# A change to a kernel

A Trainium2 kernel in raw Bass. Each change is traced through the code before it is run; then its result is given, and at the end why.

## The inputs

From the reference program:

~~~python
kernel_name = 'mk_lm_tower_d2_tok_ids768_r4_0ce7c9'
~~~

The reference program's inputs, by name, type and shape:

~~~text
x: int32 [4, 1024]
L0_tok_weight: float32 [192, 50257]
L0_attn_W_qkv: float32 [12, 16, 48]
L0_attn_b_qkv: float32 [12, 48]
L0_attn_W_out: float32 [192, 192]
L0_attn_b_out: float32 [192]
L0_ffn_router_w: float32 [192, 8]
L0_ffn_router_b: float32 [8]
L0_ffn_w1: float32 [8, 192, 512]
L0_ffn_w2: float32 [8, 192, 512]
L0_ffn_w3: float32 [8, 512, 192]
L1_attn_w_qkv: float32 [576, 192]
L1_attn_b_qkv: float32 [576]
L1_attn_w_proj: float32 [192, 192]
L1_attn_b_proj: float32 [192]
L1_attn_projection: float32 [64, 16]
L1_ffn_w_router: float32 [8, 192]
L1_ffn_expert_bias: float32 [8]
L1_ffn_Wg: float32 [8, 384, 192]
L1_ffn_Wu: float32 [8, 384, 192]
L1_ffn_Wd: float32 [8, 192, 384]
L1_ffn_sg: float32 [384, 192]
L1_ffn_su: float32 [384, 192]
L1_ffn_sd: float32 [192, 384]
~~~

## The kernel

This version passes the check below. Parts that the changes do not touch are left out, as marked.

~~~python
from contextlib import ExitStack, contextmanager
import numpy as np
import concourse.bass as bass
from concourse import mybir
F32 = mybir.dt.float32
BF16 = mybir.dt.bfloat16
I32 = mybir.dt.int32
U32 = mybir.dt.uint32
ALU = mybir.AluOpType
ACT = mybir.ActivationFunctionType
AX = mybir.AxisListType
P = 128
D = 192
DB = D - P
B, S = 4, 1024
T = B * S
NT = T // P
CT = 4
CHUNK = CT * P
TB = S // P
H, HD = 12, 16
GH = 4
NG = H // GH
GD = GH * HD
E = 8
EPS = 1e-5
SCALE0 = float(D) ** -0.5
# ... lines 28 to 35 stand in the diff
START = 1
CHUNKS = NT // CT
SHARED_IN_CLOSE = 2
SHARED_IN_ROUTE = 4
SHARED_AHEAD = 5
class Semaphores:
# ... lines 42 to 49 left out
    def ahead(self, started=(), from_zero=()):
        self.past, self.stage = self.stage, self.following
        self.following = self.take(started, from_zero)
    def __call__(self, name, start=START):
        return self.by_name[name]
    def make_ready(self, eng):
        for sem in self.waiting:
            eng.sem_inc(sem, START)
# ... lines 58 to 60 left out
def numbered(names, n):
    return [f"{name}{i}" for name in names.split() for i in range(n)]
class Chain:
    def __init__(self, eng, sem, per_turn=0, turn=0):
        self.eng, self.sem, self.base, self.n, self.per_turn = eng, sem, turn * per_turn, 0, per_turn
    def __call__(self, ins):
        self.n += 1
        ins.then_inc(self.sem, 1)
        self.eng.wait_ge(self.sem, START + self.base + self.n)
def sems(new_sem, names):
    return {n: new_sem(n) for n in names.split()}
def layer_norm_stats(nc, dve, link, tiles, stats, mv, var_eps, var_ready):
    dve.nop(nofuse=True)
    for j, tile in enumerate(tiles):
        last = nc.vector.bn_stats(stats[:, j, :], tile)
    link(last)
    dve.nop(nofuse=True)
    for j in range(len(tiles)):
        last = nc.vector.bn_aggr(mv[:, j, :], stats[:, j, :])
# ... lines 80 to 88 left out
        last = nc.vector.tensor_scalar(normed[:, j, :], tile, mv[:, j, 0:1], tmp[:, j:j + 1],
                                       ALU.subtract, ALU.mult)
# ... lines 91 to 101 left out
def max_rows_of(odd):
    return slice(DB, P) if odd else slice(0, DB)
def score_rows_of(odd):
    return slice(0, P) if odd else slice(0, SK + 1)
def load_stack(eng, s, b, g, which, odd):
    stack, order = ((s.q_stack, Q_STACK), (s.k_stack, K_STACK))[which]
    for k, part in enumerate(order):
# ... lines 109 to 119 stand in the diff
        def sb(name, shape, dt=F32):
            return ctx.enter_context(nc.sbuf_tensor("ep_" + name, shape, dt))
        h, v_nat, ps = s.h, s.v_nat, s.psum
        ids = sb("ids", [P, NT], I32)
# ... lines 124 to 131 left out
        std = sb("std", [P, 2, CT])
        tmp = sb("tmp", [P, 2, CT])
        xn = sb("xn", [P, 2, CT, D])
        xt_a = sb("xt_a", [P, 2, CHUNK])
        xt_b = sb("xt_b", [DB + 1, 2, CHUNK])
# ... lines 137 to 145 stand in the diff
        PS_XA, PS_XB, PS_QK, PS_V = 0, 1, 2, 5
        @block.gpsimd
        def _(pool):
            nc.gpsimd.memset(s.ident[:], 0.0).then_inc(m["ep_pool_link"], 1)
            pool.wait_ge(m["ep_pool_link"], START + 1)
# ... lines 151 to 156 stand in the diff
                    if t >= TB:
                        pool.wait_ge(gathered[t % TB], 16 * (t // TB))
                    pool.indirect_dma_start(out=h[:, t, :], out_offset=None, in_=a["table"],
                                            in_offset=bass.IndirectOffsetOnAxis(ap=ids[:, t:t + 1], axis=0)
                                            ).then_inc(gathered[t % TB], 16)
                for r in range(3 if chunk >= 0 else 0):
                    k, u = divmod(chunk, 2)
# ... lines 164 to 169 stand in the diff
            for dst, src in ((w_a[:], a["w0_qk_a"]), (w_b[:], a["w0_qk_b"]), (wv_a[:], a["w0_v"][0:P, :]),
                             (wv_b[:], a["w0_v"][P:D + 1, :]), (bias[:], a["b0_qk"])):
                sp.dma_start(dst, src).then_inc(m["ep_weights"], 16)
            s.semaphores.make_ready(sp)
# ... lines 174 to 179 stand in the diff
                        n = src.stop - src.start
# ... lines 181 to 192 stand in the diff
            for stack in (s.q_stack, s.k_stack):
                nc.vector.memset(stack[MAX_ODD:DB, :, 1::2, :], 0.0)
            def tiles_of(u, k):
                return [h[:, k * TB + (u * CT + j), :] for j in range(CT)]
# ... lines 197 to 201 left out
                layer_norm_stats(nc, dve, link, tiles_of(u, k), stats[:, u], mv[:, u], var_eps[:, u], two["var"][u])
            def normalise(u, k, link):
                dve.wait_ge(two["std"][u], START + k + 1)
                dve.wait_ge(two["xt_ps"][u], START + k)
                layer_norm_apply(nc, link, tiles_of(u, k), xn[:, u], mv[:, u], var_eps[:, u], std[:, u],
                                 tmp[:, u]).then_inc(two["xn"][u], 1)
            def split(u, k, r):
                dve.wait_ge(two["high"][u], START + 3 * k + r + 1)
                dve.wait_ge(two["low"][u], START + 3 * k)
                nc.vector.tensor_tensor(rest[:, u, r, :], full[:, u, r, :], parts[:, u, r, 0, :],
                                        ALU.subtract).then_inc(m["ep_rest"], 1)
                dve.wait_ge(m["ep_rest"], START + 3 * (2 * k + u) + r + 1)
                nc.vector.tensor_copy(parts[:, u, r, 1, :], rest[:, u, r, :]).then_inc(two["middle"][u], 1)
# ... lines 215 to 218 left out
            def step(this, prev, nxt):
# ... lines 220 to 226 left out
                for half in range(2):
                    dve.wait_ge(two["v_ps"][u], START + 2 * k + half + 1)
                    nc.vector.tensor_copy(v_nat[:, bass.ds(k * TB + u * CT + 2 * half, 2), :],
                                          ps[:, PS_V + half, 0:2 * D].rearrange("p (t d) -> p t d", d=D)
                                          ).then_inc(m["ep_v_left"], 1)
# ... lines 232 to 235 left out
        def _(act):
            act.wait_ge(m["ep_weights"], START + 80)
            act.wait_ge(m["ep_ones"], START + 1)
            def root(u, k):
                act.wait_ge(two["var"][u], START + k + 1)
                nc.scalar.activation(std[:, u], var_eps[:, u], ACT.Sqrt).then_inc(two["std"][u], 1)
            def copy_xt(u, k):
                act.wait_ge(two["xt_ps"][u], START + k + 1)
                act.wait_ge(two["v_ps"][u], START + 2 * k)
                nc.scalar.copy(xt_a[:, u, :], ps[:, PS_XA, :]).then_inc(two["xt"][u], 1)
                nc.scalar.copy(xt_b[0:DB, u, :], ps[0:DB, PS_XB, :]).then_inc(two["xt"][u], 1)
            def start():
                root(0, 0)
                copy_xt(0, 0)
            def step(this, prev, nxt):
                u, k = this
# ... lines 252 to 258 stand in the diff
                    if nxt and r == 0:
                        root(*nxt)
                if nxt:
                    copy_xt(*nxt)
            pipeline(act, B, start, step, lambda: None)
        @block.tensor
        def _(pe):
            pe.wait_ge(m["ep_ident"], START + 1)
            pe.wait_ge(m["ep_weights"], START + 80)
            pe.wait_ge(m["ep_ones"], START + 1)
            def transpose(u, k, prev):
                pe.wait_ge(two["xn"][u], START + k + 1)
                if prev:
                    pe.wait_ge(two["xt"][prev[0]], START + 2 * (prev[1] + 1))
# ... lines 273 to 275 left out
                last.then_inc(two["xt_ps"][u], 1)
            def step(this, prev, nxt):
                u, k = this
                pe.wait_ge(two["xt"][u], START + 2 * (k + 1))
                for r in range(3):
                    if prev:
                        pe.wait_ge(two["high"][prev[0]], START + 3 * prev[1] + r + 1)
# ... lines 283 to 287 left out
                for half in range(2):
# ... lines 289 to 294 left out
                    last.then_inc(two["v_ps"][u], 1)
# ... lines 296 to 298 left out
def softmax_attention(nc, a, s):
    with ExitStack() as ctx:
        new_sem = s.semaphores
        def sb(name, shape, dt=F32):
            return ctx.enter_context(nc.sbuf_tensor("sa_" + name, shape, dt))
        ps, v_nat, attn = s.psum, s.v_nat, s.attn
        HALF = 512
        SLOTS = 3
# ... lines 307 to 310 left out
        qst, kst, loaded = s.q_stack, s.k_stack, s.loaded
        v_ext = sb("v_ext", [P, NG, TB, GH, W])
        probs = sb("probs", [P, 2, GH, HALF])
        out_t = sb("out_t", [P, 2, HALF])
        half_max = sb("half_max", [P, NG, GH, TB, 2])
# ... lines 316 to 321 stand in the diff
            return [new_sem(f"sa_{name}{g}") for g in range(NG)]
        max_stored, max_loaded, v_ready = map(per_group, ("max_stored", "max_loaded", "v_ready"))
        scores_done, exp_done, pv_done, max_done = map(per_group, ("scores_done", "exp_done", "pv_done", "max_done"))
# ... lines 325 to 336 stand in the diff
        before = max_units(0, 0, UNITS) + [("rows", 0, 0), ("rows", 0, 1)] + max_units(1, 0, AHEAD * PER)
        def step_units(g, st, last):
            n1, n2 = g + 1, g + 2
            split, tail = [], []
            if st < STEPS - AHEAD:
                if not (last and n1 >= NG):
                    split = max_units(n1 % NG, (AHEAD + st) * PER, (AHEAD + st + 1) * PER)
            elif not (last and n2 >= NG):
                k = st - (STEPS - AHEAD)
                split = max_units(n2 % NG, k * PER, (k + 1) * PER)
            if st == 1 and g > 0:
                tail.append(("out", g - 1, 1))
            if st == TB + 1:
                tail.append(("out", g, 0))
            if st == STEPS - AHEAD + 1 and not (last and n1 >= NG):
                tail += [("rows", n1 % NG, 0), ("rows", n1 % NG, 1)]
            if st == STEPS - 1 and g == NG - 1:
                tail.append(("out", g, 1))
            return split, tail
        def order(last):
            return [u for g in range(NG) for st in range(STEPS) for part in step_units(g, st, last) for u in part]
        RING0 = len(before)
# ... lines 359 to 364 stand in the diff
            body(B - 1, True)
        def uses(b, n):
            return (RING0 + n) % SLOTS, RING // SLOTS * b + (RING0 + n) // SLOTS
        def load_max(sp, g, b):
# ... lines 369 to 371 left out
            for odd, row in enumerate((SK, MAX_ODD)):
                sp.dma_start(qst[row:row + 1, g, odd::2, :], rows[odd]).then_inc(max_loaded[g], 16)
        @block.sync
        def _(sp):
            for g in range(1, NG):
                load_stacks(sp, s, 0, g)
            for dst, src in s.out_loads(a, 0):
                sp.dma_start(dst, src).then_inc(s.out_weights, 16)
            s.semaphores.make_ready(sp)
            for n in (UNITS, UNITS + 1):
                sp.wait_ge(ring_free[n % SLOTS], START + n // SLOTS + 1)
            load_max(sp, 0, 0)
            def sequence(b, last):
                for g in range(NG):
                    if not (last and g == NG - 1):
                        n1, b1 = ((g + 1) % NG, b + (g + 1) // NG)
                        for half in range(2):
                            r, k = uses(b, place[last][("rows", n1, half)])
                            sp.wait_ge(ring_free[r], START + k + 1)
                            sp.nop(nofuse=True)
                        load_max(sp, n1, b1)
# ... lines 393 to 399 stand in the diff
        def _(pool):
            s.semaphores.clear_past()
            nc.gpsimd.memset(v_ext[:], 0.0).then_inc(v_init, 1)
            pool.wait_ge(v_init, START + 1)
            nc.gpsimd.memset(v_ext[:, :, :, :, HD:HD + 1], 1.0).then_inc(v_init, 1)
            pool.wait_ge(v_init, START + 2)
            for odd, row in enumerate((SK, MAX_ODD)):
                nc.gpsimd.memset(kst[row:row + 1, :, odd::2, :], 1.0).then_inc(ones_row, 1)
            pool.wait_ge(ones_row, START + 2)
# ... lines 409 to 424 left out
            with pool.Fori(0, B) as b:
                for g in range(NG):
                    pool.wait_ge(pv_done[g], START + STEPS * b)
                    src = v_nat[:, bass.ds(b * TB, TB), g * GD:(g + 1) * GD]
                    nc.gpsimd.tensor_copy(v_ext[:, g, :, :, 0:HD], src.rearrange("p t (s d) -> p t s d", s=GH)
# ... lines 430 to 440 stand in the diff
                elif kind == "rows":
                    nc.vector.tensor_scalar(max_rows[:, g, unit[2], :], slot[0:HD, 0:P], -1.0, None,
                                            ALU.mult).then_inc(ring_free[r], 1)
                else:
                    half = unit[2]
                    heads = slot.rearrange("p (i s w) -> p i s w", s=GH, w=W)
                    nc.vector.reciprocal(inv[:, half], heads[:, :, :, HD]).then_inc(inv_done, 1)
                    dve.wait_ge(inv_done, START + b * 2 * NG + 2 * g + half + 1)
                    dst = attn[:, bass.ds(b * TB + half * IT, IT), g * GD:(g + 1) * GD]
                    nc.vector.tensor_tensor(dst.rearrange("p i (s d) -> p i s d", s=GH), heads[:, :, :, 0:HD],
                                            inv[:, half].unsqueeze(3).to_broadcast([P, IT, GH, HD]),
                                            ALU.mult).then_inc(ring_free[r], 1)
            def combine(g, turn, n):
                for i in range(n - SLOTS + 1, n + 1):
                    r, k = turn(i)
                    dve.wait_ge(ring_free[r], START + k + 1)
                nc.vector.tensor_tensor(row_max[:, g], half_max[:, g, :, :, 0], half_max[:, g, :, :, 1],
                                        ALU.max).then_inc(max_done[g], 1)
# ... lines 459 to 465 stand in the diff
                          for n, unit in enumerate(units) if unit[0] == "rows"}
                combine_at = {g: min(last_max + SLOTS, place[last][("rows", g, 0)]) for g, last_max in newest.items()}
                for n, unit in enumerate(units):
                    r, k = uses(b, n)
                    for g, last_max in newest.items():
                        if n == combine_at[g]:
# ... lines 472 to 478 stand in the diff
            def exps(b, g, st):
                for pair in range(2):
                    act.wait_ge(scores_done[g], START + 2 * STEPS * b + 2 * st + pair + 1)
                    if pair == 0:
                        if st >= 2:
                            act.wait_ge(pv_done[g], START + STEPS * b + st - 1)
                        elif g > 0:
                            act.wait_ge(pv_done[g - 1], START + STEPS * b + STEPS - 1 + st)
                        else:
# ... lines 488 to 493 stand in the diff
                if k_half >= 2:
                    r, k = uses(b, place[last][("out", g - 1, half)])
                else:
                    r, k = uses(b - 1, place[False][("out", NG - 1, half)])
                act.wait_ge(ring_full[r], START + k + 1)
                nc.scalar.copy(out_t[:, half, :], ps[:, OUT, :]).then_inc(out_copied[half], 1)
            def sequence(b, last):
# ... lines 501 to 511 stand in the diff
            def scores(b, g, st, pair, follows):
                half, kt = st // TB, st % TB
                if pair == 0 and st == 0:
                    pe.wait_ge(loaded[g], START + 16 * LOADS * (b + 1))
# ... lines 516 to 518 left out
                for hd in (2 * pair, 2 * pair + 1):
                    rows = score_rows_of(hd % 2)
                    last = nc.tensor.matmul(ps[:, hd, :], kst[rows, g, hd, kt * P:(kt + 1) * P],
                                            qst[rows, g, hd, half * HALF:(half + 1) * HALF], start=True, stop=True)
                last.then_inc(scores_done[g], 1)
# ... lines 524 to 530 stand in the diff
                                            kst[rows, g, hd, half * 512:(half + 1) * 512], start=True, stop=True)
                elif kind == "rows":
                    heads = row_max[:, g].rearrange("p s t -> p (s t)")
                    last = nc.tensor.transpose(ps[0:HD, 4 + r, 0:P], heads[:, unit[2] * HD:(unit[2] + 1) * HD],
                                               s.ident[:])
                else:
                    half = unit[2]
                    pe.wait_ge(out_copied[half], START + NG * b + g + 1)
# ... lines 539 to 541 left out
                last.then_inc(ring_full[r], 1)
            def times_v(b, g, st):
# ... lines 544 to 546 left out
                if kt == 0:
                    pe.wait_ge(out_copied[1 - half], START + NG * b + g + half)
                pe.wait_ge(exp_done[g], START + 2 * STEPS * b + 2 * st + 2)
                for hd in range(GH):
                    last = nc.tensor.matmul(ps[hd * W:(hd + 1) * W, OUT, :], v_ext[:, g, kt, hd, :],
# ... lines 552 to 558 stand in the diff
                produce(0, unit, n % SLOTS, n // SLOTS)
# ... lines 560 to 566 stand in the diff
                    for st in range(STEPS):
                        split, tail = step_units(g, st, last)
                        final = last and g == NG - 1 and st == STEPS - 1
                        nb, ng, nst = (b, g, st + 1) if st + 1 < STEPS else (b + (g + 1) // NG, (g + 1) % NG, 0)
                        pair, left = 0, list(split)
                        for what in ORDER:
# ... lines 573 to 578 left out
                            else:
                                for unit in left[:2]:
                                    ug = unit[1]
                                    if unit[2:] == (0, 0, 0):
                                        pe.wait_ge(loaded[ug], START + 16 * LOADS * ((b if ug > g else b + 1) + 1))
# ... lines 584 to 592 left out
def close_attention(nc, a, s):
    with ExitStack() as ctx:
        new_sem = s.semaphores
        def sb(name, shape, dt=F32):
            return ctx.enter_context(nc.sbuf_tensor("ca_" + name, shape, dt))
        h, attn, ps = s.h, s.attn, s.psum
        RB = DB + 1
        wo_a, wo_b, wr_a, wr_b = s.wo_a, s.wo_b, s.wr_a, s.wr_b
        rows = sb("rows", [P, 2, CT, D])
# ... lines 602 to 608 left out
        std = sb("std", [P, 2, CT])
        tmp = sb("tmp", [P, 2, CT])
        weights = s.out_weights
        ones, chain = (new_sem("ca_" + n) for n in ("ones", "chain"))
        two = {n: [new_sem(f"ca_{n}{u}") for u in range(2)] for n in
               ("rows", "rows_ps", "rows_act", "out_ps", "var", "std", "x2", "x2_ps", "x2_act", "x2_dve",
                "logits_ps", "logits", "added")}
        block = ctx.enter_context(nc.Block())
        PS_A, PS_B, PS_O, PS_XA, PS_XB, PS_L = 0, 1, 2, 4, 5, 6
        def tiles_of(chunk, first=0, n=CT):
# ... lines 619 to 623 left out
        def _(sp):
# ... lines 625 to 632 left out
        def before(sem, u, k):
            return (sem[1], START + k) if u == 0 else (sem[0], START + k + 1)
        @block.gpsimd
        def _(pool):
# ... lines 637 to 639 left out
                nc.gpsimd.tensor_copy(rows[:, u], attn[:, tiles_of((u, k)), :]).then_inc(two["rows"][u], 1)
# ... lines 641 to 648 left out
        def _(dve):
# ... lines 650 to 673 left out
                layer_norm_stats(nc, dve, link, tiles, stats[:, u], mv[:, u], var_eps[:, u], two["var"][u])
# ... lines 675 to 686 left out
        def _(act):
# ... lines 688 to 709 left out
        def _(pe):
# ... lines 711 to 760 left out
class SharedExpert:
    PARTS = F1 // P
    LOADS = 6
    def __init__(self, a, sb, new_sem, work):
        self.xt = sb("xt", [P, 2, T])
# ... lines 766 to 775 left out
    def units(self, first, last):
# ... lines 777 to 783 left out
def up_loads(tiles, up_a, up_b):
    full, half = tiles
    return [(full[:, 0], up_a[:, 0]), (full[0:DB, 1], up_a[DB:P, 1]), (full[DB:P, 1], up_b[:, 1]),
            (half[DB:P], up_b[:, 0]), (half[0:DB], up_a[0:DB, 1])]
def shared_up(nc, pe, s, n):
    sh, ps = s.shared, s.psum
    chunk, f = divmod(n, sh.PARTS)
    gate, up = (ps[:, bank, :] for bank in sh.banks(n)[:2])
    x = [sh.xt[:, w, chunk * CHUNK:(chunk + 1) * CHUNK] for w in range(2)]
    cols = slice(f * P, (f + 1) * P)
# ... lines 794 to 799 left out
def shared_down(nc, pe, s, n):
    sh, ps = s.shared, s.psum
    chunk, f = divmod(n, sh.PARTS)
# ... lines 803 to 807 left out
        last = nc.tensor.matmul(ps[:, y + j // 2, j % 2 * D:(j % 2 + 1) * D], sh.g[:, n % 2, j * P:(j + 1) * P],
                                sh.down[:, f, :], start=(f == 0 and j % 2 == 0), stop=(f == sh.PARTS - 1),
                                skip_group_check=True)
    last.then_inc(sh.down_done, 1)
def shared_silu(nc, act, s, n):
    sh, ps = s.shared, s.psum
# ... lines 814 to 817 left out
    sh, ps = s.shared, s.psum
# ... lines 819 to 824 left out
    sh, ps = s.shared, s.psum
    y = sh.banks(chunk * sh.PARTS)[2]
    dve.wait_ge(sh.down_done, START + sh.PARTS * (chunk + 1))
    for half in range(2):
# ... lines 829 to 834 left out
def route(nc, a, s, layer, k_top):
    with ExitStack() as ctx:
        new_sem = s.semaphores
        def sb(name, shape, dt=F32):
            return ctx.enter_context(nc.sbuf_tensor(f"ro{layer}_" + name, shape, dt))
        NBLK, KT = blocks_of(k_top), k_top * NT
# ... lines 841 to 843 left out
        ps = s.psum
# ... lines 845 to 854 left out
        scores = sb("scores", [P, NT, E]) if layer == 0 else s.scores
# ... lines 856 to 874 left out
        place = sb("place", [P, KT, E])
# ... lines 876 to 884 left out
        def _(sp):
# ... lines 886 to 891 left out
        def _(pool):
# ... lines 893 to 912 left out
        def _(pe):
# ... lines 914 to 943 left out
        def _(act):
# ... lines 945 to 967 left out
        def _(dve):
# ... lines 969 to 1051 left out
def experts(nc, a, s, layer, k_top, x_tokens, y_rows, out):
    with ExitStack() as ctx:
        new_sem = s.semaphores
        def sb(name, shape, dt=F32):
            return ctx.enter_context(nc.sbuf_tensor(f"ex{layer}_" + name, shape, dt))
# ... lines 1057 to 1060 left out
        ps = s.psum
# ... lines 1062 to 1065 left out
        xt = sb("xt", [P, 2, 2, P])
# ... lines 1067 to 1082 left out
        ahead = s.shared.units(SHARED_IN_ROUTE, SHARED_AHEAD) if layer == 1 else ()
# ... lines 1084 to 1087 left out
        def _(pool):
# ... lines 1089 to 1138 left out
        def _(sp):
# ... lines 1140 to 1168 left out
        def _(act):
# ... lines 1170 to 1192 left out
        def _(dve):
# ... lines 1194 to 1253 left out
            for n in behind:
                shared_product(nc, dve, s, n)
                chunk, f = divmod(n, SharedExpert.PARTS)
# ... lines 1257 to 1267 left out
        def _(pe):
# ... lines 1269 to 1280 left out
            def transpose_x(k):
# ... lines 1282 to 1284 left out
                for u in range(2):
                    for v in range(2):
                        part = 2 * u + v
# ... lines 1288 to 1352 left out
def relu_attention_and_close(nc, a, s, y_rows):
    with ExitStack() as ctx:
        new_sem = s.semaphores
        def sb(name, shape, dt=F32):
            return ctx.enter_context(nc.sbuf_tensor("ra_" + name, shape, dt))
        h, attn, ps, sh = s.h, s.attn, s.psum, s.shared
# ... lines 1359 to 1364 left out
        R = 32
        NORM = float(HD) ** -0.25
        SLOTS = 6
# ... lines 1368 to 1375 left out
        std = sb("std", [P, 2, CT])
        tmp = sb("tmp", [P, 2, CT])
        xn = sb("xn", [P, 2, CT, D])
        xt = sb("xt", [P, 2, 2, CHUNK])
# ... lines 1380 to 1389 left out
        rows = attn[:, 2 * CT:4 * CT, :].rearrange("p (u j) d -> p u j d", u=2)
# ... lines 1391 to 1402 left out
        ones_row, chain2, var2, std2_done, x2_done = (new_sem("rc_" + n) for n in (
            "ones", "chain", "var", "std", "x2"))
        weights, out_weights = s.relu_weights, s.out_weights
# ... lines 1406 to 1409 left out
        ring_full, ring_free = ([new_sem(f"ra_{n}{i}") for i in range(SLOTS)] for n in ("ring_full", "ring_free"))
# ... lines 1411 to 1415 left out
        order = sum(front(0), [])
# ... lines 1417 to 1431 left out
        FEWER = 4
        at, taken = {}, [0] * SLOTS
        for n, unit in enumerate(order + closing):
            slot = n % SLOTS if n < len(order) else (n - len(order)) % FEWER
# ... lines 1436 to 1439 left out
        def full(unit):
# ... lines 1441 to 1444 left out
        def _(sp):
# ... lines 1446 to 1463 left out
        def _(pool):
            def close_experts(c):
                u = c % 2
                pool.wait_ge(landed[u], START + 16 * (c // 2 + 1))
                chunk = slice(c * CT, (c + 1) * CT)
# ... lines 1469 to 1480 left out
        def _(dve):
# ... lines 1482 to 1485 left out
            def close_experts(c):
                dve.wait_ge(landed[c % 2], START + 16)
                chunk = slice(c * CT, (c + 1) * CT)
# ... lines 1489 to 1611 left out
        def _(act):
# ... lines 1613 to 1702 left out
        def _(pe):
# ... lines 1704 to 1714 left out
            def project_qk(c):
                units = [("qk", c, r) for r in range(3)]
# ... lines 1717 to 1729 left out
            def project_v(c):
                units = [("v", c, i) for i in range(2)]
                claim(units)
                even, odd = (ps[:, bank(unit), :] for unit in units)
                for n in range(2):
                    cols = slice(n * D, (n + 1) * D)
# ... lines 1736 to 1773 left out
            def accumulate(c):
# ... lines 1775 to 1783 left out
                for j in range(CT):
                    first, final = u == 0 and j == 0, u == 1 and j == CT - 1
# ... lines 1786 to 1802 left out
            def outputs(c):
# ... lines 1804 to 1829 left out
                transpose_tiles(attn[:, c % 2 * CT:(c % 2 + 1) * CT, :], close_units(c, ["rows"]),
                                (slice(0, P), slice(P, D)))
# ... lines 1832 to 1920 left out
class Stores:
# ... lines 1922 to 1941 left out
    def out_loads(self, a, layer):
        w, router = a[f"w{layer}_out"], a[f"w{layer}_router"]
        low = self.wr_b[DB:P] if layer else self.wr_b[0:DB + 1]
# ... lines 1945 to 1950 left out
        self.slot = sb("slot_f", [P, P])
        self.row_up = sb("row_up", [P, 2 * NT])
        self.lane = sb("lane", [P, 1])
        self.all_ones = sb("all_ones", [P, P])
        self.before_me = sb("before_me", [P, P])
# ... lines 1956 to 1967 stand in the diff
    return ([f"ro{layer}_{n}" for n in ("chain", "shifted", "exps", "chosen", "ranks", "bias", "table_row",
                                        "table")],)
def experts_names(layer):
    names = [f"ex{layer}_{n}" for n in ("x_ps", "xt", "half", "gate_ps", "silu", "up_ps", "g", "g_ps", "g_t", "y_ps",
# ... lines 1972 to 1984 left out
        def sb(name, shape):
            return ctx.enter_context(nc.sbuf_tensor(f"w_e{layer}_{name}", shape, F32))
# ... lines 1987 to 1993 left out
def tower(nc, a, out):
    with ExitStack() as ctx:
        def sb(name, shape, dt=F32):
            return ctx.enter_context(nc.sbuf_tensor(name, shape, dt))
        def scratch(name, shape, dt=F32):
            return nc.dram_tensor(name, shape, dt, kind="Internal").ap()
# ... lines 2000 to 2003 left out
        s.ident = sb("ident", [P, P])
        s.logits = sb("logits", [P, NT, E])
        s.gate = sb("gate", [P, 2, NT])
        s.owner = sb("owner", [P, blocks_of(2)], I32)
# ... lines 2008 to 2013 stand in the diff
        s.router = RouterConstants(sb)
        s.relu_tiles(sb)
        sem = s.semaphores = Semaphores(nc)
        lasting = sem.take(LASTING)
        for n in lasting:
            nc.sync.sem_inc(n, START)
        sem.following = sem.take(*EMBED)
        sem.make_ready(nc.sync)
        nc.all_engine_barrier()
        s.out_weights, s.relu_weights = sem("out_weights"), sem("relu_weights")
        s.loaded = [sem(f"stacks_loaded{g}") for g in range(NG)]
        s.parts_sent = [sem(f"ep_sent{u}") for u in range(2)]
# ... lines 2026 to 2031 stand in the diff
            sem.ahead(*CLOSE)
            softmax_attention(nc, a, s)
        with expert_weights(nc, a, s, 0), nc.sbuf_tensor("x2_0", [P, 2, CT, D], F32) as s.x2:
            sem.ahead(*route_names(0))
            close_attention(nc, a, s)
            sem.ahead(*experts_names(0))
            route(nc, a, s, 0, 1)
            sem.ahead(*RELU)
            experts(nc, a, s, 0, 1, s.x_tokens[0], y_rows[0], out)
        with ExitStack() as layer:
            def shared_sb(name, shape):
                return layer.enter_context(nc.sbuf_tensor("sh_" + name, shape, F32))
# ... lines 2044 to 2053 left out
            sem.ahead(*route_names(1))
# ... lines 2055 to 2062 left out
def _layouts(x, L0_tok_weight, L0_attn_W_qkv, L0_attn_b_qkv, L0_attn_W_out, L0_attn_b_out, L0_ffn_router_w,
# ... lines 2064 to 2067 left out
    def rows_of(w, n):
        full = np.zeros((n * P, w.shape[-1]), f)
# ... lines 2070 to 2072 left out
    for hd in range(H):
        at = slice(hd * HD, (hd + 1) * HD)
# ... lines 2075 to 2080 left out
    for hd in range(H):
# ... lines 2082 to 2126 left out
~~~

## The check

Each version is built for the chip and then run in the instruction-level simulator with its race detector on. The run must end, and the outputs must be finite and agree with the reference within bounds. A version can fail by a data race, a semaphore race, a deadlock, NaN or inf, wrong values, a read of memory that it has not written, or a refusal by the build. The simulator fills memory that was never written with NaN and refuses most reads of bytes that still belong to an earlier tile.

## Change 1, to the kernel above

~~~diff
--- before.py
+++ after.py
@@ -28,8 +28,10 @@
 PARTS = 3
 Q_STACK = (0, 0, 1, 1, 0, 2)
 K_STACK = (0, 1, 0, 1, 2, 0)
+SENDS = 6
 SK = len(Q_STACK) * HD
 MAX_ODD = SK - DB
+LOWEST = -3.0e38
 M_FEAT = 64
 KERNEL_EPS = 0.001
 F0, F1 = 512, 384
@@ -109,11 +111,16 @@
         row = (DB + k * HD) % P if odd else k * HD
         src = s.qk_parts[which, part, bass.ds(b * D + g * GD, GD), :].rearrange("(s u r) t -> u r s t", u=2, r=HD)
         eng.dma_start(stack[row:row + HD, g, odd::2, :], src[odd]).then_inc(s.loaded[g], 16)
-STACK_LOADS = 4 * len(Q_STACK)
+def load_differences(eng, s, b, g):
+    for k, part in enumerate(K_STACK[:DB // HD]):
+        src = s.k_differences[part, bass.ds(b * D + g * GD, GD), :].rearrange("(s u r) t -> u r s t", u=2, r=HD)
+        eng.dma_start(s.d_stack[k * HD:(k + 1) * HD, g, :, :], src[0]).then_inc(s.loaded[g], 16)
+STACK_LOADS = 4 * len(Q_STACK) + DB // HD
 def load_stacks(eng, s, b, g):
     for which in range(2):
         for odd in range(2):
             load_stack(eng, s, b, g, which, odd)
+    load_differences(eng, s, b, g)
 def embed_and_project(nc, a, s):
     with ExitStack() as ctx:
         new_sem = s.semaphores
@@ -137,9 +144,11 @@
         full = sb("full", [P, 2, 3, CHUNK])
         rest = sb("rest", [P, 2, 3, CHUNK])
         parts = s.qk_split
-        m = sems(new_sem, "ep_ids ep_weights ep_ones ep_ident ep_qk_ps ep_v_left ep_link ep_pool_link ep_rest")
+        apart = sb("apart", [P, CHUNK // 2])
+        differences = s.k_split
+        m = sems(new_sem, "ep_ids ep_weights ep_ones ep_ident ep_qk_ps ep_v_left ep_link ep_pool_link ep_rest ep_apart_link")
         two = {n: [new_sem(f"ep_{n}{u}") for u in range(2)] for n in
-               ("var", "std", "xn", "xt_ps", "xt", "v_ps", "high", "middle", "low")}
+               ("var", "std", "xn", "xt_ps", "xt", "v_ps", "high", "middle", "low", "apart")}
         two["sent"] = s.parts_sent
         gathered = [new_sem(f"ep_gathered{t}", start=0) for t in range(TB)]
         block = ctx.enter_context(nc.Block())
@@ -151,6 +160,15 @@
             nc.gpsimd.affine_select(out=s.ident[:], in_=s.ident[:], compare_op=ALU.not_equal, fill=1.0, base=0,
                                     pattern=[[-1, P]], channel_multiplier=1).then_inc(m["ep_ident"], 1)
             pool.wait_ge(m["ep_ids"], START + 16)
+            def take_apart(u, k, link):
+                pool.wait_ge(two["sent"][u], START + 16 * SENDS * k)
+                for r, rows in ((1, slice(0, P)), (2, slice(DB, P))):
+                    near, far = full[rows, u, r, 0:CHUNK // 2], full[rows, u, r, CHUNK // 2:CHUNK]
+                    high, middle = (differences[rows, u, r - 1, part, :] for part in range(2))
+                    link(nc.gpsimd.tensor_tensor(apart[rows], near, far, ALU.subtract))
+                    link(nc.gpsimd.tensor_copy(high, apart[rows]))
+                    nc.gpsimd.tensor_tensor(middle, apart[rows], high, ALU.subtract).then_inc(two["apart"][u], 1)
+                    pool.wait_ge(two["apart"][u], START + 2 * k + r)
             GATHERED_AHEAD = 3
             for chunk in range(-GATHERED_AHEAD, NT // CT):
                 for t in range((chunk + GATHERED_AHEAD) * CT, min((chunk + GATHERED_AHEAD + 1) * CT, NT)):
@@ -164,6 +182,8 @@
                     pool.wait_ge(two["middle"][u], START + 3 * k + r + 1)
                     nc.gpsimd.tensor_tensor(parts[:, u, r, 2, :], rest[:, u, r, :], parts[:, u, r, 1, :],
                                             ALU.subtract).then_inc(two["low"][u], 1)
+                if chunk >= 0:
+                    take_apart(u, k, Chain(pool, m["ep_apart_link"], 4, chunk))
         @block.sync
         def _(sp):
             sp.dma_start(ids[:], a["ids"]).then_inc(m["ep_ids"], 16)
@@ -174,6 +194,7 @@
             for b in range(B):
                 for u in range(2):
                     sp.wait_ge(two["low"][u], START + 3 * (b + 1))
+                    sp.wait_ge(two["apart"][u], START + 2 * (b + 1))
                     cols = slice(u * CHUNK, (u + 1) * CHUNK)
                     for r, (src, which, row) in enumerate(((slice(0, P), 0, 0), (slice(0, P), 1, 0),
                                                            (slice(0, DB), 0, P), (slice(DB, P), 1, P))):
@@ -181,12 +202,19 @@
                         dst = s.qk_parts[which, :, bass.ds(b * D + row, n), cols]
                         sp.dma_start(dst.rearrange("c r t -> r c t"),
                                      parts[src, u, min(r, 2), :, :]).then_inc(two["sent"][u], 16)
+                    cols = slice(u * (CHUNK // 2), (u + 1) * (CHUNK // 2))
+                    for r, (src, row) in enumerate(((slice(0, P), 0), (slice(DB, P), P))):
+                        n = src.stop - src.start
+                        dst = s.k_differences[:, b * D + row:b * D + row + n, cols]
+                        sp.dma_start(dst.rearrange("c r t -> r c t"), differences[src, u, r]).then_inc(two["sent"][u], 16)
                     early = 2 * b + u - 3
                     if early == 0:
                         for w in range(2):
-                            sp.wait_ge(two["sent"][w], START + 64)
+                            sp.wait_ge(two["sent"][w], START + 16 * SENDS)
                     if 0 <= early < 4:
                         load_stack(sp, s, 0, 0, early // 2, early % 2)
+                    if early == 3:
+                        load_differences(sp, s, 0, 0)
         @block.vector
         def _(dve):
             nc.vector.memset(xt_b[DB:DB + 1, :, :], 1.0).then_inc(m["ep_ones"], 1)
@@ -252,7 +280,8 @@
                 for r in range(3):
                     act.wait_ge(m["ep_qk_ps"], START + 3 * (2 * k + u) + r + 1)
                     act.wait_ge(two["middle"][u], START + 3 * k)
-                    act.wait_ge(two["sent"][u], START + 64 * k)
+                    act.wait_ge(two["sent"][u], START + 16 * SENDS * k)
+                    act.wait_ge(two["apart"][u], START + 2 * k)
                     nc.scalar.activation(full[:, u, r, :], ps[:, PS_QK + r, :], ACT.Identity, bias=bias[:, r:r + 1])
                     nc.scalar.activation(parts[:, u, r, 0, :], ps[:, PS_QK + r, :], ACT.Identity,
                                          bias=bias[:, r:r + 1]).then_inc(two["high"][u], 1)
@@ -316,6 +345,7 @@
         row_max = sb("row_max", [P, NG, GH, TB])
         max_rows = sb("max_rows", [HD, NG, 2, P], BF16)
         inv = sb("inv", [P, 2, IT, GH])
+        ahead_of = sb("ahead_of", [P, 2, HALF])
         count_up = sb("count_up", [P, P], I32)
         max_dram = nc.dram_tensor("max_rows_dram", [NG, GH * TB, P], BF16, kind="Internal").ap()
         def per_group(name):
@@ -325,12 +355,17 @@
         ring_full = [new_sem(f"sa_ring_full{r}") for r in range(SLOTS)]
         ring_free = [new_sem(f"sa_ring_free{r}") for r in range(SLOTS)]
         out_copied = [new_sem(f"sa_out_copied{r}") for r in range(2)]
-        inv_done, v_init, ones_row, constants = (new_sem("sa_" + n)
-                                                 for n in ("inv_done", "v_init", "ones_row", "constants"))
+        inv_done, v_init, ones_row, constants, half_set = (
+            new_sem("sa_" + n) for n in ("inv_done", "v_init", "ones_row", "constants", "half_set"))
         LOADS = STACK_LOADS
         block = ctx.enter_context(nc.Block())
         def max_units(g, first, last):
-            return [("max", g, k // (4 * TB) * 2 + k % 2, k // 4 % TB, k // 2 % 2) for k in range(first, last)]
+            units = []
+            for k in range(first, last):
+                odd, half, qt, hd = k % 2, k // 2 % 2, k // 4 % TB, k // (4 * TB) * 2
+                units.append(("max", g, hd + 1, qt, half) if odd else
+                             ("both" if half else "difference", g, hd, qt, half))
+            return units
         UNITS = GH * TB * 2
         AHEAD = 5
         PER = UNITS // STEPS
@@ -359,6 +394,13 @@
         RING = len(order(False))
         assert RING % SLOTS == 0
         place = {last: {u: n for n, u in enumerate(order(last))} for last in (False, True)}
+        AHEAD_UNITS = [n for n, u in enumerate(before) if u[0] == "difference"]
+        def differences_of(last):
+            return [n for n, u in enumerate(order(last)) if u[0] == "difference"]
+        buffer_of = {last: {n: (len(AHEAD_UNITS) + i) % 2 for i, n in enumerate(differences_of(last))}
+                     for last in (False, True)}
+        PER_TURN = len(differences_of(False))
+        assert PER_TURN % 2 == 0
         def turns(eng, body):
             with eng.Fori(0, B - 1) as b:
                 body(b, False)
@@ -393,7 +435,7 @@
                     if not last:
                         sp.wait_ge(scores_done[g], START + 2 * STEPS * (b + 1))
                         for u in range(2):
-                            sp.wait_ge(s.parts_sent[u], START + 4 * 16 * (b + 2))
+                            sp.wait_ge(s.parts_sent[u], START + SENDS * 16 * (b + 2))
                         load_stacks(sp, s, b + 1, g)
             turns(sp, sequence)
         @block.gpsimd
@@ -430,11 +472,23 @@
                                           ).then_inc(v_ready[g], 1)
         @block.vector
         def _(dve):
-            def consume(b, n, unit, r, k):
+            for g in range(NG):
+                nc.vector.memset(half_max[:, g, 0::2, :, 1], LOWEST).then_inc(half_set, 1)
+            dve.wait_ge(half_set, START + NG)
+            def consume(b, n, unit, r, k, near=None, u=0):
                 kind, g = unit[0], unit[1]
+                if kind == "difference":
+                    return
                 slot = ps[:, 4 + r, :]
                 dve.wait_ge(ring_full[r], START + k + 1)
-                if kind == "max":
+                if kind == "both":
+                    hd, qt, _ = unit[2:]
+                    r_near, k_near = near
+                    dve.wait_ge(ring_free[r_near], START + k_near + 1)
+                    dve.nop(nofuse=True)
+                    nc.vector.tensor_tensor_reduce(ahead_of[:, u], slot, ahead_of[:, u], 1.0, LOWEST, ALU.add, ALU.max,
+                                                   half_max[:, g, hd, qt, 0:1]).then_inc(ring_free[r], 1)
+                elif kind == "max":
                     hd, qt, half = unit[2:]
                     nc.vector.tensor_reduce(half_max[:, g, hd, qt, half:half + 1], slot, AX.X,
                                             ALU.max).then_inc(ring_free[r], 1)
@@ -459,7 +513,12 @@
             for n, unit in enumerate(before):
                 if unit[0] == "rows" and unit[2] == 0:
                     combine(unit[1], lambda i: (i % SLOTS, i // SLOTS), n - 1)
-                consume(0, n, unit, n % SLOTS, n // SLOTS)
+                if unit[0] == "both":
+                    near = n - 2
+                    consume(0, n, unit, n % SLOTS, n // SLOTS, (near % SLOTS, near // SLOTS),
+                            AHEAD_UNITS.index(near) % 2)
+                else:
+                    consume(0, n, unit, n % SLOTS, n // SLOTS)
             def sequence(b, last):
                 units = order(last)
                 newest = {unit[1]: max(i for i, u in enumerate(units[:n]) if u[:2] == ("max", unit[1]))
@@ -472,7 +531,11 @@
                             combine(g, lambda i: uses(b, i), last_max)
                     if unit[0] == "rows":
                         dve.wait_ge(max_stored[unit[1]], START + 16 * (b + 1 if unit[1] == 0 else b))
-                    consume(b, n, unit, r, k)
+                    if unit[0] == "both":
+                        near = place[last][("difference",) + unit[1:4] + (0,)]
+                        consume(b, n, unit, r, k, uses(b, near), buffer_of[last][near])
+                    else:
+                        consume(b, n, unit, r, k)
             turns(dve, sequence)
         @block.scalar
         def _(act):
@@ -488,6 +551,14 @@
                             act.wait_ge(pv_done[NG - 1], START + STEPS * b)
                     nc.scalar.activation(probs[:, st % 2, 2 * pair:2 * pair + 2, :], ps[:, 2 * pair:2 * pair + 2, :],
                                          ACT.Exp, scale=SCALE0).then_inc(exp_done[g], 1)
+            def ahead(r, k, u, r_taken, k_taken):
+                act.wait_ge(ring_full[r], START + k + 1)
+                act.wait_ge(ring_free[r_taken], START + k_taken + 1)
+                nc.scalar.activation(ahead_of[:, u], ps[:, 4 + r, :], ACT.Relu).then_inc(ring_free[r], 1)
+            def ahead_in_turn(b, n, last):
+                i = differences_of(last).index(n)
+                taken = differences_of(last)[i - 2] + 2 if i >= 2 else differences_of(False)[i - 2] + 3 - RING
+                ahead(*uses(b, n), buffer_of[last][n], *uses(b, taken))
             def copy_out(b, g, half, last):
                 act.wait_ge(pv_done[g], START + STEPS * b + TB * (half + 1))
                 k_half = 2 * g + half
@@ -501,11 +572,21 @@
                 for g in range(NG):
                     for st in range(STEPS):
                         exps(b, g, st)
+                        for unit in step_units(g, st, last)[0]:
+                            if unit[0] == "difference":
+                                ahead_in_turn(b, place[last][unit], last)
                         if st == 0 and g > 0:
                             copy_out(b, g - 1, 1, last)
                         if st == TB:
                             copy_out(b, g, 0, last)
                 copy_out(b, NG - 1, 1, last)
+            for i, n in enumerate(AHEAD_UNITS):
+                act.wait_ge(ring_full[n % SLOTS], START + n // SLOTS + 1)
+                if i >= 2:
+                    taken = AHEAD_UNITS[i - 2] + 2
+                    act.wait_ge(ring_free[taken % SLOTS], START + taken // SLOTS + 1)
+                nc.scalar.activation(ahead_of[:, i % 2], ps[:, 4 + n % SLOTS, :], ACT.Relu
+                                     ).then_inc(ring_free[n % SLOTS], 1)
             turns(act, sequence)
         @block.tensor
         def _(pe):
@@ -524,7 +605,15 @@
             def produce(b, unit, r, k):
                 kind, g = unit[0], unit[1]
                 pe.wait_ge(ring_free[r], START + k)
-                if kind == "max":
+                if kind in ("difference", "both"):
+                    hd, qt, _ = unit[2:]
+                    rows = max_rows_of(0)
+                    slot, keys = ps[:, 4 + r, :], s.d_stack[rows, g, hd // 2, :]
+                    if kind == "both":
+                        slot = slot.rearrange("p (c j) -> p c j", c=2)
+                        keys = kst[rows, g, hd, :].rearrange("p (c f j) -> p c f j", c=2, f=2)[:, :, 1, :]
+                    last = nc.tensor.matmul(slot, qst[rows, g, hd, qt * P:(qt + 1) * P], keys, start=True, stop=True)
+                elif kind == "max":
                     hd, qt, half = unit[2:]
                     rows = max_rows_of(hd % 2)
                     last = nc.tensor.matmul(ps[:, 4 + r, :], qst[rows, g, hd, qt * P:(qt + 1) * P],
@@ -552,7 +641,7 @@
                                             probs[:, st % 2, hd, :], start=(kt == 0), stop=(kt == TB - 1))
                 last.then_inc(pv_done[g], 1)
             for n, unit in enumerate(before):
-                if unit[0] == "max" and unit[2:] == (0, 0, 0):
+                if unit[0] == "difference" and unit[2:] == (0, 0, 0):
                     pe.wait_ge(loaded[unit[1]], START + 16 * LOADS)
                 if unit[0] == "rows":
                     pe.wait_ge(max_done[unit[1]], START + 1)
@@ -560,7 +649,7 @@
             pe.wait_ge(ones_row, START + 2)
             for pair in range(2):
                 scores(0, 0, 0, pair, None)
-            ORDER = ("scores", "scores", "maxima", "outputs", "maxima")
+            ORDER = ("scores", "maxima", "scores", "maxima", "outputs")
             def sequence(b, last):
                 n = 0
                 for g in range(NG):
@@ -1956,12 +2045,12 @@
 LASTING = (numbered("stacks_loaded", NG) + numbered("ep_sent x0_saved x1_saved", 2) + ["out_weights", "relu_weights"]
            + ["experts0_loaded", "experts1_loaded"]
            + ["sh_" + n for n in ("loaded", "gate_ps", "up_ps", "silu", "up_left", "g", "down", "y_copied", "y_added")])
-EMBED = (["ep_" + n for n in ("ids", "weights", "ones", "ident", "qk_ps", "v_left", "link", "pool_link", "rest")]
-         + numbered("ep_var ep_std ep_xn ep_xt_ps ep_xt ep_v_ps ep_high ep_middle ep_low", 2),
+EMBED = (["ep_" + n for n in ("ids", "weights", "ones", "ident", "qk_ps", "v_left", "link", "pool_link", "rest", "apart_link")]
+         + numbered("ep_var ep_std ep_xn ep_xt_ps ep_xt ep_v_ps ep_high ep_middle ep_low ep_apart", 2),
          numbered("ep_gathered", TB))
 ATTENTION = (numbered("sa_max_stored sa_max_loaded sa_v_ready sa_scores_done sa_exp_done sa_pv_done sa_max_done", NG)
              + numbered("sa_ring_full sa_ring_free", 3) + numbered("sa_out_copied", 2)
-             + ["sa_inv_done", "sa_v_init", "sa_ones_row", "sa_constants"],)
+             + ["sa_inv_done", "sa_v_init", "sa_ones_row", "sa_constants", "sa_half_set"],)
 CLOSE = (["ca_ones", "ca_chain"] + numbered("ca_rows ca_rows_ps ca_rows_act ca_out_ps ca_var ca_std ca_x2 ca_x2_ps "
                                             "ca_x2_act ca_x2_dve ca_logits_ps ca_logits ca_added", 2),)
 def route_names(layer):
@@ -2008,6 +2097,7 @@
         s.slot_tokens = sb("slot_tokens", [P, blocks_of(2)], U32)
         s.slot_rows = sb("slot_rows", [P, blocks_of(2)], U32)
         s.qk_parts = scratch("qk_parts", [2, PARTS, B * D, S], BF16)
+        s.k_differences = scratch("k_differences", [2, B * D, S // 2], BF16)
         s.x_tokens = [scratch(f"x_tokens{i}", [T, D]) for i in range(2)]
         y_rows = [scratch(f"y_rows{i}", [(i + 1) * T + P, D]) for i in range(2)]
         s.out_tiles(sb)
@@ -2026,6 +2116,8 @@
         with (nc.sbuf_tensor("v_nat", [P, NT, D], F32) as s.v_nat,
               nc.sbuf_tensor("q_stack", [P, NG, GH, S], BF16) as s.q_stack,
               nc.sbuf_tensor("k_stack", [P, NG, GH, S], BF16) as s.k_stack,
+              nc.sbuf_tensor("d_stack", [DB, NG, GH // 2, S // 2], BF16) as s.d_stack,
+              nc.sbuf_tensor("k_split", [P, 2, 2, 2, CHUNK // 2], BF16) as s.k_split,
               nc.sbuf_tensor("qk_split", [P, 2, 3, PARTS, CHUNK], BF16) as s.qk_split):
             sem.ahead(*ATTENTION)
             embed_and_project(nc, a, s)
~~~

### Trace

1. Hunks in order.
   - Constants `SENDS = 6` and `LOWEST`.
   - `load_differences` into `s.d_stack`, with `STACK_LOADS` raised from 24 to 28.
   - Embed: tile `apart`, semaphores `ep_apart_link` and `ep_apart0/1`, pool routine `take_apart`, two more sends per (b, u), load at `early == 3`, waits in ACT.
   - Attention: `ahead_of`, `half_set`, units "difference" and "both", buffer tables, `SENDS` in the reload wait.
   - DVE memset and `tensor_tensor_reduce`; ACT Relu units; PE matmuls against `d_stack`; `ORDER` changed.
   - Semaphore name lists, DRAM `k_differences`, tiles `d_stack` and `k_split`.

2. Arithmetic intent. `near` is columns 0:256 of a 512-token chunk and `far` is 256:512. "difference" gives q·(near−far), ACT applies Relu, and "both" adds q·far and takes the maximum. far + relu(near−far) equals max(near, far). Do the columns pair up? `k_differences` takes columns `u*256:(u+1)*256`, so column c*256+j is chunk c. "both" selects `"p (c f j) -> p c f j", c=2, f=2)[:, :, 1, :]`, far half of chunk c, position j. Both outputs have 512 columns, one PSUM bank. They pair.

3. Rows of the stack. `K_STACK[:4]` is (0,1,0,1), four blocks of 16 rows filling 0:64, matching `max_rows_of(0)` and q parts (0,0,1,1). `src[0]` is the even heads, shape [16, 2, 512]; the destination `[16, g, :, :]` is [16, 2, 512]. Reads use `hd // 2` for even hd. Every row and column of `d_stack` that is read is written.

4. `take_apart`. Row sources: r=1 holds K rows 0–127; r=2 holds K in partitions 64–127, as the sends `(slice(0, P), 1, 0)` and `(slice(DB, P), 1, P)` show. The Chain makes 4 links per chunk, with `per_turn` 4 and turn = chunk: chunk 0 waits START+1..4 and chunk 7 waits START+29..32. `apart[u]` rises by 2 per k, and `START + 2 * k + r` with r=1,2 is exact. So the next overwrite of `apart` follows its last reader.
   Is `full` ready? Pool has waited `middle` for r+1, behind DVE's wait on `high`, and ACT issues `high` on the instruction after the `full` write. ScalarE is a strict FIFO in the Trainium skill's PSUM page. The operands are all SBUF, so GpSimd may take them.

5. Reuse in embed. Could ACT overwrite `full` early? `act.wait_ge(two["apart"][u], START + 2 * k)` holds it until the previous batch was differenced. Could Pool overwrite `differences` during a send? `START + 16 * SENDS * k` is START + 96k, and SP issues 4+2 DMAs of 16 each, so the full count is required.
   Is there a cycle? Pool at k needs sends of k−1, which need apart of k−1, already done. Can later sends fill the `early == 0` wait? The b=1 sends follow `low` and `apart` of k=1, whose producers already required 96. No ambiguity.

6. Loads. Group 0 gets 24 from four `load_stack` calls plus 4 at `early == 3`, 28 in all; groups 1 and 2 get 28 through `load_stacks`. PE waits 16·28 before "difference" (0,0,0), and the sequence's `unit[2:] == (0, 0, 0)` still meets the first unit. Reload waits `scores_done` for the whole turn, which lies behind every difference matmul of that group on PE, whose matmuls complete in program order (TensorE page). `SENDS * 16 * (b + 2)` reaches 384 at b=2, the exact total.

7. Ring. UNITS=64, STEPS=16, PER=4, so each step has one quartet: difference, max, both, max. Thus "both" is always difference+2, also at turn boundaries. RING0=64+2+20=86; RING=192+6+6=204, 68 per slot. Each use frees once: ACT for a difference (DVE returns), DVE for the rest. PE's `ring_free[r] >= START + k` separates successive increments, so mixing engines on `ring_free` creates no ambiguous count.

8. `ahead_of` reuse. There are 16+5=21 leading differences, so the last uses buffer 0 and i=0 of a turn uses buffer 1; 48 per turn keeps parity. For i<2 the wait is `differences_of(False)[i - 2] + 3 - RING`. Why +3? The order ends in a quartet and then ("out", 2, 1), so the last differences sit at RING−9 and RING−5, giving −6 and −2. For b=0 those indices are RING0−6 and RING0−2, the "both" units of the leading list. For b≥1 they are the max after the "both", and the Trainium skill's PSUM page gives VectorE a strict FIFO queue. FIFO is issue order; is completion claimed? The kernel already relies on one increment closing a run of DVE instructions: `layer_norm_stats` links only `last` before `bn_aggr` reads them all. More directly, the vector page says the next op does not start until the pipe empties, so the "both" has finished reading before the max ends. In the last turn, i<2 still refers to the preceding False turn, as it must.

9. DVE side. "both" waits `ring_free` of the difference, so Relu has landed. `tensor_tensor_reduce` has one PSUM and one SBUF input, within the one-PSUM-input rule, and fp32 output. Its in-place output is element for element. The argument order cannot be checked from the printed lines. Column 1 of even heads: `half_max[:, g, 0::2, :, 1]` is set to LOWEST before use and never overwritten, so `combine` reads defined bytes. `newest` looks for "max", and the last unit of a group is a max; its three waited units are max, both, max, every one freed by DVE.

10. Deadlock with `ORDER`. PE step st: scores(st+1) pair 0, difference, max, scores pair 1, both, max, `times_v(st)`. The final max needs the difference slot freed by Relu(st). ACT reaches that after exps(st), which needs scores of st (PE step st−1) and `times_v(st-2)`: no cycle. At st=0 `times_v` needs `copy_out(g-1, 1)`; ACT runs it after Relu(st=0), whose difference now precedes `times_v`. At st=8 the same holds for `copy_out(g, 0)`. At (2,15), ("out",2,1) needs `copy_out`, which needs `times_v(15)`; lines 584 to 592 are left out, but the unit list puts the tail after all four maxima.
    Leading list: ACT drains all 21 differences before `turns`, with `taken = AHEAD_UNITS[i - 2] + 2`, so PE's leading loop progresses.

11. Names and space. Every new semaphore appears in EMBED or ATTENTION. New bytes per partition: `d_stack` 6144, `k_split` 4096, `apart` 1024 in embed or `ahead_of` 4096 in attention, hence 11264 or 14336. Large printed tiles (`h` and `attn` apparently 24576 each, `v_nat` 24576, stacks 49152, `qk_split` 18432, embed tiles 38912) leave room below about 208 KiB, but lasting tiles are left out, so no total can be formed. This stays a residual risk.

12. Weighing. No ordering fault was found. The riskiest access is ACT's overwrite of `ahead_of` across turns, closed by `+ 3 - RING` with its wait on `ring_free`. Remaining doubt is SBUF space and the argument form of `tensor_tensor_reduce`. The forecast is a pass.

Verdict before the run: it passes the check (chance of passing: 77 in 100).

### Result

The version failed with a data race.

~~~text
RaceCondition: Serialization hazard (Pool instruction with Q7 core 4 reading SBUF partitions 64-79 then Pool instruction with Q7 core 0 reading SBUF partitions 64-79): the earlier instruction completes at semaphore $152 >= 32 and engine Pool has only waited for $152 >= 16 when the current instruction issues; two Q7 cores both reading, or both writing, the same 16 SBUF partitions at the same time can corrupt data and hang the Pool engine (seen on trn2 hardware). Make the Pool engine wait for the earlier instruction's completion before it issues the current one.
Earlier instruction:
I-148 :  PL DMACopy out=[dt.float32@h_set+1536:[[6144, 128], [1, 192]]] in=[dt.float32@table_set:[[192, 50257], [1, 192]], dt.int32@ep_ids_set+8:[[32, 128], [1, 1]], R[Pool_last_index_146]] queue=qPoolDynamic mode=Copy oob_is_err=True cce_op=AluOpType.bypass single_packet=False ant_dge_precooked=False  update:S[ep_gathered0]+=16
Current instruction:
I-190 :  PL TensorTensor wait:S[ep_apart0]>=2 out=[dt.float32@ep_apart_set+16384:[[256, 64], [1, 256]]] in=[dt.float32@ep_full_set+197632:[[3072, 64], [1, 256]], dt.float32@ep_full_set+197888:[[3072, 64], [1, 256]]] op=AluOpType.subtract  update:S[ep_apart_link]++1
~~~

## Trying a fix

The earlier instruction is the gather of tile 8 (`h` offset 1536 = 8·192, `ids` offset 8), issued in pass `chunk = -1`. Before it, Pool waited only for `ep_gathered0` at 16; its own completion makes 32, which Pool first awaits at t = 16, in chunk 1. The current instruction is the first subtraction of `take_apart` for chunk 0, r = 2: `ep_apart` offset 16384 = 64·256, so it starts at partition 64. Q7 cores count from an operand's start partition, so `slice(DB, P)` gives partitions 64-79 to core 0, while the gather read them through core 4. The added r = 2 slice sets this off. A repair must restore the core mapping or drain gathers; starting at partition 0 keeps them in flight. All three r = 2 instructions share `rows`; the SP sends are not Pool computation.

~~~diff
--- before.py
+++ after.py
@@ -163,5 +163,5 @@
             def take_apart(u, k, link):
                 pool.wait_ge(two["sent"][u], START + 16 * SENDS * k)
-                for r, rows in ((1, slice(0, P)), (2, slice(DB, P))):
+                for r, rows in ((1, slice(0, P)), (2, slice(0, P))):
                     near, far = full[rows, u, r, 0:CHUNK // 2], full[rows, u, r, CHUNK // 2:CHUNK]
                     high, middle = (differences[rows, u, r - 1, part, :] for part in range(2))
~~~

With `rows` starting at partition 0, core 4 serves partitions 64-79 in the gathers and in all of `take_apart`. The extra lower half reads `full[0:DB, u, 2]`, which ACT writes, and fills `differences[0:DB, u, 1]`, which no send reads. Links, counts and space stay unchanged, and the build has already accepted the tiles and `tensor_tensor_reduce`. The remaining risk is a fault in the attention part, hidden behind this early stop; a pass is likelier. Chance of passing: 77 in 100.

The patched version passed the check.

The run confirms that starting r = 2 at partition 0 removes the reported conflict, and that no later check fails; the patched version was not run on a chip. The patch cures the fault and adds no wait. It gives up no part of the change: partitions 0-63 of `differences[:, u, 1]` are written but not sent. "A repair must restore the core mapping or drain gathers" is too narrow: moving the work off Pool would also remove the conflict.

## Why change 1 failed

Two Q7 cores must not both read, or both write, the same 16 partitions at once, and cores are counted from the operand's start partition; the message states the first half. Before the change, the printed Pool computation in the embed loop, the `low` subtraction on `parts[:, u, r, 2, :]`, started at partition 0, so its cores matched those of the gathers.

The message says that this can corrupt data and hang the Pool engine, and that it was seen on trn2.

The trace in hindsight. Step 4 went wrong. It quoted the row sources and closed the engine check with "The operands are all SBUF, so GpSimd may take them." It checked memory legality and never asked which Q7 core touches which partitions when `rows` is `slice(DB, P)`. It looked at the links inside `take_apart` but not at the gathers on the same queue. Step 12's "No ordering fault was found" and its choice of the `ahead_of` overwrite as the riskiest access follow from that gap and are wrong.

The printed `pool.wait_ge(gathered[t % TB], 16 * (t // TB))` covers the earlier gather of that semaphore, not gather `t` itself. By chunk 0's `take_apart`, gathers 8 to 15 have been issued without a printed wait of Pool for their own completion. The GPSIMD page also warns that consecutive Pool instructions are no barrier between cores.

Step 8's statement that the next op does not start until the pipe empties leaves out the vector page's own note that a next op that is not held starts earlier.

The ring counts in steps 7 and 8 recount correctly. The two doubts of step 12, SBUF space and the argument form of `tensor_tensor_reduce`, are settled for this check by the passing run.

To carry over. When a change adds a Pool compute instruction, or moves its start partition, so that it and an earlier Pool instruction start at different partitions, work out which Q7 core serves each 16 partitions in both. Then check that Pool's waits, or an explicit drain, cover the completion of every earlier Pool instruction, gathers included, in which another core reads the same 16 partitions that the new one reads, or writes the same 16 partitions that it writes.
